# A change to a kernel

A Trainium2 kernel in raw Bass. Each change is traced through the code before it is run; then its result is given, and at the end why.

## The inputs

From the reference program:

~~~python
kernel_name = 'mk_conv_preact_d4_conv_nchw2048_r4_3a6150'
~~~

The reference program's inputs, by name, type and shape:

~~~text
x: float32 [4, 512, 16, 16]
L0_conv_w1: float32 [64, 512]
L0_conv_b1: float32 [64]
L0_conv_w2: float32 [64, 512]
L0_conv_b2: float32 [64]
L0_conv_w3: float32 [512, 512]
L0_conv_b3: float32 [512]
L0_conv_alpha: float32 [1]
L1_conv_conv_w: float32 [512, 512, 1, 9]
L1_conv_conv_b: float32 [512]
L1_conv_prelu_a: float32 []
L2_conv_w1: float32 [64, 512]
L2_conv_b1: float32 [64]
L2_conv_w2: float32 [64, 512]
L2_conv_b2: float32 [64]
L2_conv_w3: float32 [512, 512]
L2_conv_b3: float32 [512]
L2_conv_alpha: float32 [1]
L3_conv_W: float32 [512, 512, 9, 1]
L3_conv_b: float32 [512]
~~~

## The kernel

This version passes the check below. Parts that the changes do not touch are left out, as marked.

~~~python
from contextlib import ExitStack
import concourse.bass as bass
from concourse import mybir
from concourse.alu_op_type import AluOpType as ALU
F32 = mybir.dt.float32
BF16 = mybir.dt.bfloat16
ACT = mybir.ActivationFunctionType
AX_X = mybir.AxisListType.X
P = 128
N = 4
C = 512
K = C // P
T = 16
POS = T * T
PC = POS // P
D = C // 8
G = 32
CG = C // G
COLS = N * T
NC = N * K
# ... lines 21 to 29 stand in the diff
ORDER = [(0, 0), (0, 1), (0, 2), (1, 0), (1, 1), (2, 0), (2, 1), (3, 0), (3, 1),
         (1, 2), (2, 2), (3, 2), (0, 3), (1, 3), (2, 3), (3, 3)]
class NormSems:
    def __init__(self, sem, l):
        self.stats = sem(f"stats_ready{l}")
        if l == 2:
            self.halves = sem("half_stats_ready")
# ... lines 37 to 43 left out
        self.rstd = sem(f"rstd_ready{l}")
        self.neg = sem(f"mean_negated{l}")
        self.done = sem(f"norm_ready{l}")
class AttentionSems:
# ... lines 48 to 55 stand in the diff
        self.r_ready = sem(f"r_ready{l}")
        self.s_mm = sem(f"s_mm{l}")
# ... lines 58 to 61 left out
        self.pt_copied = sem(f"pt_copied{l}")
        self.o_mm = sem(f"o_mm{l}")
# ... lines 64 to 71 stand in the diff
    def __init__(self, sem, l):
        units = range(K)
        self.scaled = sem(f"first_state_scaled{l}")
        self.bias = sem(f"input_bias{l}")
        self.inb = sem(f"inputs_ready{l}")
        self.early = sem(f"first_inputs_ready{l}")
        self.y = [sem(f"products_done{l}_{u}") for u in units]
        if l == 1:
            self.sloped = [sem(f"sloped_branch_ready_{u}") for u in units]
            self.summed = [sem(f"first_products_summed_{u}") for u in units]
# ... lines 82 to 84 left out
        self.state = [sem(f"state_ready{l}_{u}") for u in units]
        self.taken = sem(f"state_taken{l}")
        self.last_in = sem(f"last_input{l}")
        self.result = sem(f"last_strip_done{l}")
def preact_stack(nc, a):
    with ExitStack() as ctx:
        def sb(name, shape, dt=F32):
            return ctx.enter_context(nc.sbuf_tensor(name, shape, dt))
        def sem(name):
            return ctx.enter_context(nc.semaphore(name))
        banks = ctx.enter_context(nc.psum_tensor("banks", [P, 8, 512], F32))
        bank = [banks[:, b] for b in range(8)]
        scores = banks.rearrange("p b c -> p (b c)")[:, 512 - POS:512 + POS]
        x0 = sb("x0", [P, N, K, POS])
        xT = sb("xT", [P, N, PC, C])
        par = sb("par", [P, NPAR])
        ident = sb("ident", [P, P])
        gavg = sb("gavg", [P, P])
        gavg4 = sb("gavg4", [P, P])
        centre = sb("centre", [P, 2, P])
# ... lines 105 to 111 stand in the diff
        dev = sb("dev", [P, NC, SETS])
        dev2 = sb("dev2", [P, NC, SETS])
# ... lines 114 to 122 left out
        rstd = sb("rstd", [P, NC])
        gneg = sb("gneg", [P, NC])
        nmr = sb("nmr", [P, NC])
# ... lines 126 to 132 stand in the diff
        probT = sb("probT", [P, PC, POS])
        mx = sb("mx", [P, PC])
        nmx = sb("nmx", [P, PC])
        rsum = sb("rsum", [P, PC])
        rrec = sb("rrec", [P, PC])
        rel = sb("rel", [P, K, POS])
        rx = sb("rx", [P, K, POS])
        shift = sb("shift", [P, NC])
        shifted = sb("shifted", [P, K, POS])
        state = sb("state", [P, 2, K, COLS])
        inb = sb("inb", [P, T, K, COLS])
        sloped = sb("sloped", [P, K, COLS])
        share = sb("share", [P, 2, K, COLS])
        rest = sb("rest", [P, K, COLS])
        negb = sb("negb", [P, K])
        bmr = sb("bmr", [P, NC])
        oma = sb("oma", [P, 1])
        sign = sb("sign", [P, 1])
        signal = sb("signal", [P, 2])
        signb = sb("signb", [P, K])
        bent = sb("bent", [P, K])
        s_half = [sem(f"first_image_loaded{h}") for h in range(2)]
        s_x = [None] + [sem(f"x_loaded{n}") for n in range(1, N)]
        s_xT = [sem(f"xT_loaded{n}") for n in range(N)]
        s_shift = sem("shift_ready")
# ... lines 158 to 167 left out
        s_out = sem("out_stored")
        norm = [NormSems(sem, l) for l in range(4)]
# ... lines 170 to 186 stand in the diff
        by_vector = {0: 3, 2: 2}
        def centred(l, r):
# ... lines 189 to 191 left out
        def images(engine, image):
            image(0, 0, first=True)
            with engine.Fori(0, (N - 2) // 2) as pair:
# ... lines 195 to 200 stand in the diff
        @block.sync
        def _(sp):
            sp.dma_start(x0[:, 0, 0:K // 2], a["x"][:, 0, 0:K // 2]).then_inc(s_half[0], 16)
            sp.dma_start(centre[:], a["centre"]).then_inc(s_gavg, 16)
            sp.dma_start(gavg[:], a["gavg"]).then_inc(s_gavg, 16)
            sp.dma_start(par[:], a["par"]).then_inc(s_small, 16)
            sp.dma_start(ident[:], a["ident"]).then_inc(s_small, 16)
            sp.dma_start(w3[0][:], a["w3_0"]).then_inc(s_w3[0], 16)
            for n in range(1, N):
                sp.dma_start(x0[:, n], a["x"][:, n]).then_inc(s_x[n], 16)
# ... lines 211 to 220 left out
            for p in range(2):
                sp.wait_ge(scan[3].result, (p + 1) * K // 2)
                ks = slice(p * K // 2, (p + 1) * K // 2)
# ... lines 224 to 226 left out
        def _(pe):
            def keep_warm(count, b):
                for _ in range(count):
                    nc.tensor.matmul(bank[b], zeros[:, 0:P], zeros[:], start=True, stop=True)
            def group_means(l, r):
                s = norm[l]
                c0, c1 = norm_rounds(l)[r]
                if in_halves(l, r):
                    pe.wait_ge(s.halves, 2 * K)
                    pe.wait_ge(s_gavg4, 1)
                    nc.tensor.matmul(bank[4][:, 0:K * 2 * SETS], gavg4[:], st4[:, :, :, 1],
                                     start=True, stop=True).then_inc(s.mean, 1)
                    return
                pe.wait_ge(s.stats, c1 if l != 2 else c1 - K)
                nc.tensor.matmul(bank[4][:, 0:(c1 - c0) * SETS], gavg[:], st[:, c0:c1, :, 1],
                                 start=True, stop=True).then_inc(s.mean, 1)
            def group_variances(l, r):
                s = norm[l]
                c0, c1 = norm_rounds(l)[r]
                pe.wait_ge(s.vadd, r + 1)
                if in_halves(l, r):
                    nc.tensor.matmul(bank[5][:, 0:K * 2 * SETS], gavg4[:], vadd4[:], start=True, stop=True)\
                        .then_inc(s.var, 1)
                    return
                nc.tensor.matmul(bank[5][:, 0:(c1 - c0) * SETS], gavg[:], vadd[:, c0:c1],
                                 start=True, stop=True).then_inc(s.var, 1)
            def set_deviations(l, r):
                s = norm[l]
                c0, c1 = norm_rounds(l)[r]
# ... lines 256 to 261 left out
            def summed_variances(l, r):
                s = norm[l]
                c0, c1 = norm_rounds(l)[r]
# ... lines 265 to 269 left out
            def attention(l):
# ... lines 271 to 275 left out
                def relu_branch(xn_s, m, done, ks=range(K)):
                    for k in ks:
                        mm = nc.tensor.matmul(bank[2 + m // 2][:, m % 2 * POS:(m % 2 + 1) * POS],
                                              w3[l][:, k, m * P:(m + 1) * P], xn_s[:, k],
                                              start=(k == 0), stop=(k == K - 1))
                    if done:
                        mm.then_inc(s.a_mm, 1)
                if l == 0:
                    pe.wait_ge(s_small, 32)
                def image(n, h, first=False, last=False):
                    for k in range(K):
                        pe.wait_ge(s.xn_ready, n * K + k + 1)
                        mm = nc.tensor.matmul(bank[1][:, 0:POS], w12[l][:, k], xn[h][:, k],
# ... lines 289 to 307 stand in the diff
                    for ic in range(PC):
                        rows = slice(ic * D, (ic + 1) * D)
# ... lines 310 to 325 stand in the diff
                        for ic in range(PC):
# ... lines 327 to 352 stand in the diff
                for j, (k, m) in enumerate(ORDER):
                    first = all(o[1] != m for o in ORDER[:j])
# ... lines 355 to 357 left out
                    if k not in seen:
                        pe.wait_ge(s.state[k], q + 1)
                        seen.add(k)
                    for c in range(0, P, TILE):
                        mm = nc.tensor.matmul(
# ... lines 363 to 366 left out
            def clear_banks():
                pe.wait_ge(norm[1].gvar, 2)
                for b in range(K, 2 * K):
                    mm = nc.tensor.matmul(bank[b][:, 0:COLS], zeros[:, 0:P], zeros[:, 0:COLS],
                                          start=True, stop=True, skip_group_check=True)
                mm.then_inc(scan[1].cleared, 1)
# ... lines 373 to 379 left out
            def relu_scan():
                pe.wait_ge(s_wc[3], 16)
                with pe.Fori(0, T - 1) as i:
# ... lines 383 to 388 stand in the diff
                    group_means(l, r)
                    keep_warm(WARM_MEANS[l], WARM_BANK[l])
                    summed_variances(l, r)
                else:
                    group_means(l, r)
                    keep_warm(WARM_MEANS[l], WARM_BANK[l])
# ... lines 395 to 407 left out
        def _(act):
            act.dma_start(x0[:, 0, K // 2:], a["x"][:, 0, K // 2:]).then_inc(s_half[1], 16)
            act.dma_start(w12[0][:], a["w12_0"]).then_inc(s_w12[0], 16)
            def attention(l, b12, b3):
                s = att[l]
                def image(n, h, first=False, last=False):
                    act.wait_ge(s.e_mm, n + 1)
                    for rows in (slice(0, D), slice(D, 2 * D)):
                        nc.scalar.activation(e1[rows], bank[1][0:D, 0:POS], ACT.Relu,
# ... lines 417 to 425 stand in the diff
                                             bias=nmx[:, ic:ic + 1], accum_out=rsum[:, ic:ic + 1])\
                            .then_inc(s.exp_done, 1)
                    def normalise_next():
                        act.wait_ge(norm[l].done, 2)
                        for k in range(K):
                            src, dst = image_in(l, n + 1)[:, k], xn[1 - h][:, k]
                            if l == 2:
                                dst = dst.rearrange("p (t j) -> p t j", t=T)
                            c = (n + 1) * K + k
                            nc.scalar.activation(dst, src, ACT.Identity, bias=nmr[:, bass.ds(c, 1)],
                                                 scale=rstd[:, bass.ds(c, 1)]).then_inc(s.xn_ready, 1)
                    for m in range(K):
                        if m == 0:
                            act.wait_ge(s.a_mm, n * 2 + 1)
                        if m == 2:
                            act.wait_ge(s.pt_mm, n * PC + 1)
                            nc.scalar.copy(by_rows(l, probT[:, 0]), in_order(l, bank[1][:, 0:POS])).then_inc(s.pt_copied, 1)
                            if not last and not first:
                                normalise_next()
                            act.wait_ge(s.a_mm, n * 2 + 2)
                        nc.scalar.activation(rel[:, m], bank[2 + m // 2][:, m % 2 * POS:(m % 2 + 1) * POS],
                                             ACT.Relu, bias=par[:, b3 + m:b3 + m + 1]).then_inc(s.r_ready, 1)
# ... lines 448 to 461 stand in the diff
                s = scan[1]
                if isinstance(q, int) and q == 1:
                    act.wait_ge(s.cleared, 1)
                elif not (isinstance(q, int) and q == 0):
                    for k in range(K):
                        act.wait_ge(s.state[k], q)
                if not (isinstance(q, int) and q == 0):
                    nc.scalar.copy(banks[:, K * h:K * h + K, 0:COLS], inb[:, t]).then_inc(s.seeded, 1)
                nc.scalar.activation(share[:, h], inb[:, t], ACT.Identity, scale=oma[:, 0:1]).then_inc(s.share, 1)
# ... lines 471 to 482 stand in the diff
                        step_inputs(i * 2 + EARLY - 1 + h, i * 2 + EARLY + h, h)
                step_inputs(T - 2, T - 1, 0)
                act.wait_ge(s.taken, T - 1)
                step_inputs(T - 1, T - 2, 1)
                with act.Fori(0, (T - 4) // 2) as i:
                    last = i * -2 + (T - 3)
                    for h in range(2):
                        step_inputs(i * 2 + T + h, last + -h, h)
                step_inputs(2 * T - 4, 1, 0)
                act.wait_ge(s.last_in, 1)
                step_inputs(2 * T - 3, 0, 1)
            act.wait_ge(s_zeros, 1)
            nc.scalar.activation(warm[:], zeros[:, 0:1], ACT.Exp)
# ... lines 496 to 503 stand in the diff
            def link(ins):
                chain[0] += 1
                ins.then_inc(s_dve, 1)
                dve.wait_ge(s_dve, chain[0])
            def column_stats(l, n, k, src):
                nc.vector.bn_stats(st[:, n * K + k].rearrange("p a b -> p (a b)"), src).then_inc(norm[l].stats, 1)
# ... lines 510 to 525 stand in the diff
                nc.vector.tensor_scalar(svar4[:], st4[:, :, :, 2], 2 * SETS / POS, EPS, ALU.mult, ALU.add)\
                    .then_inc(s_dve, 1)
                chain[0] += 1
                dve.wait_ge(s.mean, r + 1)
                link(nc.vector.reduce_sum(gmean[:, 0:K], bank[4][:, 0:K * 2 * SETS]
# ... lines 531 to 534 left out
                nc.vector.tensor_tensor(vadd4[:], svar4[:], dev42[:], ALU.add).then_inc(s.vadd, 1)
                nc.vector.tensor_scalar(gneg[:, 0:K], gmean[:, 0:K], -1.0, None, ALU.mult).then_inc(s.neg, 1)
            def set_variances(l, r):
                s = norm[l]
                c0, c1 = norm_rounds(l)[r]
                if in_halves(l, r):
                    half_variances(l, r)
                    return
                dve.wait_ge(s.stats, c1 if l != 2 else c1 - K)
                if centred(l, r):
                    nc.vector.tensor_scalar(svar[:, c0:c1], st[:, c0:c1, :, 2], SETS / POS, EPS, ALU.mult, ALU.add)\
                        .then_inc(s.svar, 1)
                    deviations = bank[7][:, 0:(c1 - c0) * SETS].rearrange("p (c s) -> p c s", s=SETS)
                    dve.wait_ge(s.dev, 1)
                    link(nc.vector.tensor_copy(dev[:, c0:c1], deviations))
                    nc.vector.tensor_tensor(dev2[:, c0:c1], dev[:, c0:c1], dev[:, c0:c1], ALU.mult).then_inc(s.vadd, 1)
                    dve.wait_ge(s.mean, r + 1)
                    link(nc.vector.reduce_sum(gmean[:, c0:c1], bank[4][:, 0:(c1 - c0) * SETS]
                                              .rearrange("p (c s) -> p c s", s=SETS), AX_X))
                    nc.vector.tensor_scalar(gneg[:, c0:c1], gmean[:, c0:c1], -1.0, None, ALU.mult).then_inc(s.neg, 1)
                    return
                nc.vector.tensor_scalar(svar[:, c0:c1], st[:, c0:c1, :, 2], SETS / POS, EPS, ALU.mult, ALU.add)\
                    .then_inc(s_dve, 1)
                chain[0] += 1
                dve.wait_ge(s.mean, r + 1)
                link(nc.vector.reduce_sum(gmean[:, c0:c1], bank[4][:, 0:(c1 - c0) * SETS]
                                          .rearrange("p (c s) -> p c s", s=SETS), AX_X))
                link(nc.vector.tensor_tensor(dev[:, c0:c1], st[:, c0:c1, :, 1],
                                             gmean[:, c0:c1].unsqueeze(2).to_broadcast([P, c1 - c0, SETS]),
                                             ALU.subtract))
                link(nc.vector.tensor_tensor(dev2[:, c0:c1], dev[:, c0:c1], dev[:, c0:c1], ALU.mult))
                nc.vector.tensor_tensor(vadd[:, c0:c1], svar[:, c0:c1], dev2[:, c0:c1], ALU.add).then_inc(s.vadd, 1)
                nc.vector.tensor_scalar(gneg[:, c0:c1], gmean[:, c0:c1], -1.0, None, ALU.mult).then_inc(s.neg, 1)
            def variances(l, r):
                s = norm[l]
                c0, c1 = norm_rounds(l)[r]
# ... lines 571 to 577 left out
            def normalise_first(l):
                for k in range(K):
                    dve.wait_ge(norm[l].rstd, k * 2 // K + 1)
                    dst = xn[0][:, k]
                    if l == 2:
                        dst = dst.rearrange("p (t j) -> p t j", t=T)
                    nc.vector.tensor_scalar(dst, image_in(l, 0)[:, k], gmean[:, k:k + 1], rstd[:, k:k + 1],
                                            ALU.subtract, ALU.mult).then_inc(att[l].xn_ready, 1)
# ... lines 586 to 605 stand in the diff
                    dve.wait_ge(s.exp_done, (n + 1) * PC)
                    nc.vector.reciprocal(rrec[:], rsum[:]).then_inc(s.chain, 1)
                    dve.wait_ge(s.chain, n * 2 + 2)
                    for ic in range(PC):
# ... lines 610 to 631 stand in the diff
                    nc.vector.tensor_copy(by_rows(l, probT[:, 1]), in_order(l, bank[0][:, 0:POS])).then_inc(s.pt_copied, 1)
                    for m in range(2, by_vector[l] if last else K):
                        add_residual(m)
                    for m in range(K):
                        dve.wait_ge(s.o_mm, n * K + m + 1)
                        if last and m >= by_vector[l]:
                            dve.wait_ge(s.rx_pool, m - by_vector[l] + 1)
# ... lines 639 to 666 stand in the diff
                place = slice((N - 1) * T, COLS)
                for ks in (range(K // 2), range(K // 2, K)):
# ... lines 669 to 680 stand in the diff
                nc.vector.tensor_tensor(inb[:, 1:EARLY, :, place], inb[:, 1:EARLY, :, place],
                                        cb.unsqueeze(1).unsqueeze(3).to_broadcast([P, EARLY - 1, K, T]), ALU.add)\
                    .then_inc(s.early, 1)
                def product(k, h):
# ... lines 685 to 696 stand in the diff
                def prelu_sum(q, t, h, k):
                    dve.wait_ge(s.y[k], q + 1)
                    nc.vector.tensor_tensor(rest[:, k], product(k, h), inb[:, t, k], ALU.add).then_inc(s.summed[k], 1)
                def prelu_sloped(q, t, h, k):
                    if isinstance(q, int) and q == 0:
                        dve.wait_ge(s.summed[k], 1)
                    else:
                        dve.wait_ge(s.y[k], q + 1)
                    nc.vector.scalar_tensor_tensor(sloped[:, k], summed(q, k, h), par[:, PA_1:PA_1 + 1],
# ... lines 706 to 713 stand in the diff
                        relu_state(q, t, h, k)
# ... lines 715 to 746 left out
                with dve.Fori(0, (T - 4) // 2) as i:
                    last = i * -2 + (T - 3)
# ... lines 749 to 763 left out
            def signed_constants():
                dve.wait_ge(s_dve, chain[0])
                nc.vector.tensor_scalar(signb[:], par[:, CB_1:CB_1 + K], sign[:, 0:1], None, ALU.mult).then_inc(s_dve, 1)
                chain[0] += 1
                for i, al in enumerate((AL_0, AL_2)):
                    nc.vector.tensor_scalar(signal[:, i:i + 1], par[:, al:al + 1], sign[:, 0:1], None, ALU.mult)\
                        .then_inc(s_dve, 1)
                    chain[0] += 1
                dve.wait_ge(s_dve, chain[0])
# ... lines 773 to 784 stand in the diff
                        half_stats(0, (k,))
                set_variances(l, 0)
                if l == 0:
                    signs()
                variances(l, 0)
# ... lines 790 to 810 stand in the diff
                return signb[:] if l == 1 else par[:, CB_3:CB_3 + K]
            def input_bias(l, r, c0, c1):
                pool.wait_ge(norm[l].done, r + 1)
                nc.gpsimd.tensor_tensor(bmr[:, c0:c1].rearrange("p (n k) -> p n k", k=K),
                                        nmr[:, c0:c1].rearrange("p (n k) -> p n k", k=K),
                                        layer_bias(l).unsqueeze(1).to_broadcast([P, (c1 - c0) // K, K]), ALU.add)\
                    .then_inc(scan[l].bias, 1)
            def inverse_std(l):
                s = norm[l]
                done = 0
                for r, (c0, c1) in enumerate(norm_rounds(l)):
                    width = K // 2 if c1 - c0 == K else c1 - c0
                    pool.wait_ge(s.gvar, r + 1)
                    for c in range(c0, c1, width):
                        nc.gpsimd.tensor_tensor(rstd[:, c:c + width], gvar[:, c:c + width], mhalf[:, c:c + width],
                                                ALU.pow).then_inc(s.rstd, 1)
                        done += 1
                    pool.wait_ge(s.neg, r + 1)
                    pool.wait_ge(s.rstd, done)
                    nc.gpsimd.tensor_tensor(nmr[:, c0:c1], gneg[:, c0:c1], rstd[:, c0:c1], ALU.mult)\
                        .then_inc(s.done, 1)
                    if l in scan:
# ... lines 833 to 866 stand in the diff
                    pool.wait_ge(s.state[u], 1)
                pool.wait_ge(s.early, K + 1)
                if l == 1:
# ... lines 870 to 876 stand in the diff
                        for u in units:
                            pool.wait_ge(s.state[u], t + 1)
                        nc.gpsimd.tensor_tensor(inb[:, t], state[:, 1 - h], bias, ALU.add).then_inc(s.taken, 1)
# ... lines 880 to 886 stand in the diff
                    for h in range(2):
                        add_state(i * 2 + T + h, last + -h, h)
            def signed_weights():
                pool.wait_ge(s_sign, 1)
                for w, loaded, done in ((w12[2], s_w12[2], s_signed12), (w3[2], s_w3[2], s_signed3)):
                    pool.wait_ge(loaded, 16)
                    for k in range(K):
                        nc.gpsimd.tensor_tensor(w[:, k], w[:, k], sign[:, 0:1].to_broadcast([P, w.shape[2]]), ALU.mult)\
                            .then_inc(done, 1)
            pool.wait_ge(s_mhalf, 1)
# ... lines 897 to 906 stand in the diff
    from concourse.bass_utils import run_bass_kernel_spmd
# ... lines 908 to 913 left out
        return np.repeat(np.asarray(v).reshape(1, 1), P, axis=0)
    i = {k: np.asarray(v) for k, v in inputs.items()}
    par = np.concatenate(
# ... lines 917 to 945 left out
~~~

## The check

Each version is built for the chip and then run in the instruction-level simulator with its race detector on. The run must end, and the outputs must be finite and agree with the reference within bounds. A version can fail by a data race, a semaphore race, a deadlock, NaN or inf, wrong values, a read of memory that it has not written, or a refusal by the build. The simulator fills memory that was never written with NaN and refuses most reads of bytes that still belong to an earlier tile.

## Change 1, to the kernel above

~~~diff
--- before.py
+++ after.py
@@ -21,9 +21,9 @@
 EPS = 1e-5
 B12_0, B3_0, AL_0, CB_1, PA_1, B12_2, B3_2, AL_2, CB_3, NPAR = 0, 1, 5, 6, 10, 11, 12, 16, 17, 21
 SETS = 2
-WARM_STATS = [13, 4, 9, 4]
-WARM_MEANS = [1, 1, 3, 1]
-WARM_VARIANCES = [7, 5, 6, 5]
+WARM_STATS = [13, 5, 0, 5]
+WARM_MEANS = [1, 1, 0, 1]
+WARM_VARIANCES = [7, 6, 4, 7]
 WARM_BANK = [3, 3, 3, 3]
 EARLY = 3
 TILE = 64
@@ -48,8 +48,8 @@
     def __init__(self, sem, l):
         self.xn_ready = sem(f"xn_ready{l}")
         if l == 2:
-            self.xnT_mm = sem("xnT_mm")
-            self.xnT_copied = sem("xnT_copied")
+            self.xT_mm = sem("xT_mm")
+            self.xT_copied = sem("xT_copied")
         self.e_mm = sem(f"e_mm{l}")
         self.e_ready = sem(f"e_ready{l}")
         self.a_mm = sem(f"a_mm{l}")
@@ -64,8 +64,7 @@
         self.rx_done = sem(f"rx_done{l}")
         self.rx_half = sem(f"rx_started_by_gpsimd{l}")
         self.rx_pool = sem(f"rx_done_by_gpsimd{l}")
-        if l == 0:
-            self.shifted = sem("shifted_input")
+        self.shifted = sem(f"shifted_input{l}")
         self.x_done = sem(f"x_done{l}")
         self.chain = sem(f"softmax_chain{l}")
 class ScanSems:
@@ -105,7 +104,7 @@
         w12 = {l: sb(f"w12_{l}", [P, K, 2 * D]) for l in (0, 2)}
         w3 = {l: sb(f"w3_{l}", [P, K, C]) for l in (0, 2)}
         wc = {l: sb(f"wc_{l}", [P, K, C]) for l in (1, 3)}
-        xw = sb("xw", [P, T, K, COLS])
+        xw = sb("xw", [P, N, K, POS])
         xh = sb("xh", [P, T, K, COLS])
         st = sb("st", [P, NC, SETS, 3])
         svar = sb("svar", [P, NC, SETS])
@@ -126,7 +125,6 @@
         zeros = sb("zeros", [P, 512], BF16)
         warm = sb("warm", [P, 1])
         xn = [sb(f"xn{s}", [P, K, POS]) for s in range(2)]
-        xnT = sb("xnT", [P, PC, C])
         e1 = sb("e1", [2 * D, POS])
         e2 = sb("e2", [2 * D, POS])
         prob = sb("prob", [P, PC, POS])
@@ -170,17 +168,19 @@
         att = {l: AttentionSems(sem, l) for l in (0, 2)}
         scan = {l: ScanSems(sem, l) for l in (1, 3)}
         s_dve = sem("vector_chain")
-        image_rows = {0: xw, 2: xh}
+        strips = {1: xw.rearrange("p n k (t j) -> p t k n j", j=T), 3: xh.rearrange("p t k (n j) -> p t k n j", n=N)}
+        def by_image(v):
+            return v.rearrange("p k (n j) -> p k n j", n=N)
         def image_in(l, n):
             if l == 0:
                 return x0[:, n]
-            return xw.rearrange("p w k (n h) -> p n k w h", n=N)[:, n]
+            return xw.rearrange("p n k (w h) -> p n k w h", h=T)[:, n]
         def by_rows(l, v):
             return v if l == 0 else v.rearrange("p (h w) -> p w h", w=T)
         def in_order(l, v):
             return v if l == 0 else v.rearrange("p (w h) -> p w h", h=T)
         def image_out(l, n):
-            return image_rows[l].rearrange("p t k (n j) -> p n k t j", n=N)[:, n]
+            return strips[l + 1].rearrange("p t k n j -> p n k t j")[:, n]
         def norm_rounds(l):
             first = K if l in (0, 2) else NC - K
             return [(0, first), (first, NC)]
@@ -195,6 +195,9 @@
                 image(pair * 2 + 1, 1)
                 image(pair * 2 + 2, 0)
             image(N - 1, 1, last=True)
+        turns = [(pc, n) for pc in reversed(range(PC)) for n in range(N)]
+        def turn_bank(g):
+            return bank[(0, 1, 2, 3, 6, 7, 0, 2)[g]]
         def o_bank(m):
             return bank[(4, 7, 5, 6)[m]][:, 0:POS]
         block = ctx.enter_context(nc.Block())
@@ -289,19 +292,13 @@
                                               start=(k == 0), stop=(k == K - 1))
                     mm.then_inc(s.e_mm, 1)
                     if not first:
-                        pe.wait_ge(s.x_done, n * K)
-                    if l == 2:
-                        for pc in range(PC):
-                            for k in range(K):
-                                mm = nc.tensor.transpose(bank[6 + pc][:, k * P:(k + 1) * P],
-                                                         xn[h][:, k, pc * P:(pc + 1) * P], ident[:])
-                            mm.then_inc(s.xnT_mm, 1)
+                        pe.wait_ge(s.r_ready, n * K)
                     if first:
                         if l == 0:
                             pe.wait_ge(s_w3[l], 16)
                         else:
                             pe.wait_ge(s_signed3, K)
-                    ahead = 1 if l == 0 else 0
+                    ahead = 1
                     relu_branch(xn[h], 0, False)
                     relu_branch(xn[h], 1, False, range(ahead))
                     pe.wait_ge(s.e_ready, (n + 1) * 4)
@@ -310,16 +307,18 @@
                         mm = nc.tensor.matmul(scores[:, ic * POS:(ic + 1) * POS],
                                               e1[rows, ic * P:(ic + 1) * P], e2[rows], start=True, stop=True)
                     mm.then_inc(s.s_mm, 1)
-                    if first:
+                    if first and l == 2:
                         group_means(l, 1)
                     if last:
                         group_means(l + 1, 0)
                     relu_branch(xn[h], 1, True, range(ahead, K))
-                    if first:
+                    if first and l == 2:
                         group_variances(l, 1)
                     if last:
                         group_variances(l + 1, 0)
                     relu_branch(xn[h], 2, False)
+                    if first and l == 0:
+                        group_means(l, 1)
                     relu_branch(xn[h], 3, False, range(ahead))
                     pe.wait_ge(s.p_ready, (n + 1) * PC)
                     for jc in range(PC):
@@ -327,26 +326,40 @@
                             mm = nc.tensor.transpose(bank[1 - jc][:, ic * P:(ic + 1) * P],
                                                      prob[:, ic, jc * P:(jc + 1) * P], ident[:])
                         mm.then_inc(s.pt_mm, 1)
+                    if first and l == 0:
+                        group_variances(l, 1)
                     relu_branch(xn[h], 3, True, range(ahead, K))
                     if l == 0:
                         pe.wait_ge(s_xT[n], 16)
                     else:
-                        pe.wait_ge(s.xnT_copied, (n + 1) * PC)
+                        pe.wait_ge(s.xT_copied, N + n + 1)
                     pe.wait_ge(s.pt_copied, (n + 1) * PC)
-                    by_position = xT[:, n] if l == 0 else xnT
+                    if not first:
+                        pe.wait_ge(s.x_done, n * K)
+                    by_position = xT[:, n]
                     for m in range(K):
                         for jc in range(PC):
                             mm = nc.tensor.matmul(o_bank(m),
                                                   by_position[:, jc, m * P:(m + 1) * P], probT[:, jc],
                                                   start=(jc == 0), stop=(jc == PC - 1))
                         mm.then_inc(s.o_mm, 1)
-                        if m == 1:
-                            pe.wait_ge(s.r_ready, (n + 1) * K)
-                if l == 0:
-                    for n in range(N):
-                        image(n, n % 2, first=n == 0, last=n == N - 1)
-                else:
-                    images(pe, image)
+                for n in range(N):
+                    image(n, n % 2, first=n == 0, last=n == N - 1)
+            def turn(gs):
+                s = att[2]
+                for g in gs:
+                    pc, n = turns[g]
+                    if pc == 1:
+                        pe.wait_ge(scan[1].taken, T + T // 2)
+                    else:
+                        pe.wait_ge(scan[1].taken, 2 * T - 2)
+                        pe.wait_ge(scan[1].result, K)
+                    if g >= 6:
+                        pe.wait_ge(s.xT_copied, (1, 3)[g - 6])
+                    for k in range(K):
+                        mm = nc.tensor.transpose(turn_bank(g)[:, k * P:(k + 1) * P],
+                                                 xw[:, n, k, pc * P:(pc + 1) * P], ident[:])
+                    mm.then_inc(s.xT_mm, 1)
             def scan_step(l, q, h, seeded):
                 s = scan[l]
                 seen = set()
@@ -383,6 +396,17 @@
                     for h in range(2):
                         scan_step(3, i * 2 + h, h, False)
             def critical_norm(l, r):
+                if l == 2:
+                    turn(range(0, 4))
+                    group_means(l, r)
+                    turn(range(4, 6))
+                    group_variances(l, r)
+                    turn(range(6, 8))
+                    pe.wait_ge(att[2].xT_copied, 4)
+                    keep_warm(WARM_VARIANCES[l], WARM_BANK[l])
+                    return
+                if l:
+                    pe.wait_ge(att[l - 1].r_ready, N * K)
                 keep_warm(WARM_STATS[l], WARM_BANK[l])
                 if centred(l, r):
                     set_deviations(l, r)
@@ -417,9 +441,6 @@
                                              bias=par[0:D, b12:b12 + 1]).then_inc(s.e_ready, 1)
                         nc.scalar.activation(e2[rows], bank[1][D:2 * D, 0:POS], ACT.Relu,
                                              bias=par[D:2 * D, b12:b12 + 1]).then_inc(s.e_ready, 1)
-                    if l == 2:
-                        act.wait_ge(s.xnT_mm, n * PC + 1)
-                        nc.scalar.copy(xnT[:, 0], bank[6]).then_inc(s.xnT_copied, 1)
                     act.wait_ge(s.nmx_ready, n + 1)
                     for ic in range(PC):
                         nc.scalar.activation(prob[:, ic], scores[:, ic * POS:(ic + 1) * POS], ACT.Exp,
@@ -448,14 +469,14 @@
                     if first:
                         normalise_next()
                     if last:
-                        scan_inputs(l + 1, image_rows[l], 0, range(N - 1), 1)
+                        scan_inputs(l + 1, 0, range(N - 1), 1)
                 images(act, image)
-            def scan_inputs(l, xr, r, ns, t0, ks=range(K)):
+            def scan_inputs(l, r, ns, t0, ks=range(K)):
                 act.wait_ge(scan[l].bias, r + 1)
                 for n in ns:
                     for k in ks:
                         c = n * K + k
-                        nc.scalar.activation(inb[:, t0:, k, n * T:(n + 1) * T], xr[:, t0:, k, n * T:(n + 1) * T],
+                        nc.scalar.activation(inb[:, t0:, k, n * T:(n + 1) * T], strips[l][:, t0:, k, n],
                                              ACT.Identity, bias=bmr[:, c:c + 1], scale=rstd[:, c:c + 1])\
                             .then_inc(scan[l].inb, 1)
             def step_inputs(q, t, h):
@@ -471,12 +492,12 @@
             def prelu_inputs():
                 s = scan[1]
                 act.wait_ge(s_sign, 1)
-                scan_inputs(1, xw, 1, (N - 1,), EARLY, range(K // 2))
+                scan_inputs(1, 1, (N - 1,), EARLY, range(K // 2))
                 act.wait_ge(s.inb, NC - K)
                 act.wait_ge(s.early, K + 1)
                 step_inputs(0, 1, 0)
                 step_inputs(1, 2, 1)
-                scan_inputs(1, xw, 1, (N - 1,), EARLY, range(K // 2, K))
+                scan_inputs(1, 1, (N - 1,), EARLY, range(K // 2, K))
                 act.wait_ge(s.inb, NC)
                 with act.Fori(0, (T - 1 - EARLY) // 2) as i:
                     for h in range(2):
@@ -496,8 +517,11 @@
             act.wait_ge(s_small, 32)
             attention(0, B12_0, B3_0)
             prelu_inputs()
+            for g, (pc, n) in enumerate(turns):
+                act.wait_ge(att[2].xT_mm, g + 1)
+                nc.scalar.copy(xT[:, n, pc], turn_bank(g)).then_inc(att[2].xT_copied, 1)
             attention(2, B12_2, B3_2)
-            scan_inputs(3, xh, 1, (N - 1,), EARLY)
+            scan_inputs(3, 1, (N - 1,), EARLY)
         @block.vector
         def _(dve):
             chain = [0]
@@ -510,16 +534,17 @@
             def image_stats(l, n):
                 for k in range(K):
                     if l == 0:
+                        if n and k == 0:
+                            dve.wait_ge(s_x[n], 16)
                         if n == 0 and k % (K // 2) == 0:
                             dve.wait_ge(s_half[k // (K // 2)], 16)
                         column_stats(0, n, k, x0[:, n, k])
                     else:
-                        column_stats(2, n, k, xw[:, :, k, n * T:(n + 1) * T])
+                        column_stats(2, n, k, xw[:, n, k])
             def half_stats(h, ks):
-                strips = slice(h * T // 2, (h + 1) * T // 2)
                 for k in ks:
                     nc.vector.bn_stats(st4[:, k, h * SETS:(h + 1) * SETS].rearrange("p a b -> p (a b)"),
-                                       xw[:, strips, k, 0:T]).then_inc(norm[2].halves, 1)
+                                       xw[:, 0, k, h * P:(h + 1) * P]).then_inc(norm[2].halves, 1)
             def half_variances(l, r):
                 s = norm[l]
                 dve.wait_ge(s.halves, 2 * K)
@@ -586,20 +611,27 @@
             def attention(l, alpha):
                 s = att[l]
                 def image(n, h, first=False, last=False):
-                    if l == 0:
-                        dve.wait_ge(s_shift, 1 if first else 2)
+                    def shifted_input():
+                        dve.wait_ge(s_shift, (1 if first else 2) + l)
                         for m in range(K):
-                            nc.vector.tensor_scalar(shifted[:, m], x0[:, n, m], shift[:, bass.ds(n * K + m, 1)],
-                                                    sign[:, 0:1], ALU.add, ALU.mult).then_inc(s.shifted, 1)
-                    if l == 2:
-                        dve.wait_ge(s.xnT_mm, n * PC + 2)
-                        nc.vector.tensor_copy(xnT[:, 1], bank[7]).then_inc(s.xnT_copied, 1)
+                            moved = shift[:, bass.ds(n * K + m, 1)]
+                            if l == 0:
+                                nc.vector.tensor_scalar(shifted[:, m], x0[:, n, m], moved, sign[:, 0:1],
+                                                        ALU.add, ALU.mult).then_inc(s.shifted, 1)
+                            else:
+                                nc.vector.tensor_scalar(in_order(l, shifted[:, m]), image_in(l, n)[:, m],
+                                                        sign[:, 0:1], moved, ALU.mult, ALU.add)\
+                                    .then_inc(s.shifted, 1)
+                    if not first:
+                        shifted_input()
                     dve.wait_ge(s.s_mm, n + 1)
                     nc.vector.reduce_max(mx[:], scores.rearrange("p (c j) -> p c j", c=PC), AX_X)\
                         .then_inc(s.chain, 1)
                     dve.wait_ge(s.chain, n * 2 + 1)
                     nc.vector.tensor_scalar(nmx[:], mx[:], -1.0, None, ALU.mult).then_inc(s.nmx_ready, 1)
-                    if first:
+                    if first and l == 0:
+                        image_stats(l, N - 1)
+                    if first and l == 2:
                         set_variances(l, 1)
                     if last:
                         set_variances(l + 1, 0)
@@ -610,22 +642,22 @@
                         nc.vector.tensor_scalar(prob[:, ic], prob[:, ic], rrec[:, ic:ic + 1],
                                                 alpha, ALU.mult, ALU.mult)\
                             .then_inc(s.p_ready, 1)
+                    if first and l == 0:
+                        set_variances(l, 1)
                     if first:
                         variances(l, 1)
+                        shifted_input()
                     if last:
                         variances(l + 1, 0)
                     def add_residual(m):
                         dve.wait_ge(s.r_ready, n * K + m + 1)
-                        dst, r, x = rx[:, m], rel[:, m], image_in(l, n)[:, m]
-                        if l == 2:
-                            dst, r = by_rows(l, dst), r.rearrange("p (w h) -> p w h", h=T)
+                        dve.wait_ge(s.shifted, n * K + m + 1)
                         if l == 0:
-                            dve.wait_ge(s.shifted, n * K + m + 1)
-                            nc.vector.scalar_tensor_tensor(dst, r, sign[:, 0:1], shifted[:, m], ALU.mult, ALU.add)\
-                                .then_inc(s.rx_done, 1)
+                            nc.vector.scalar_tensor_tensor(rx[:, m], rel[:, m], sign[:, 0:1], shifted[:, m],
+                                                           ALU.mult, ALU.add).then_inc(s.rx_done, 1)
                         else:
-                            nc.vector.scalar_tensor_tensor(dst, x, sign[:, 0:1], r, ALU.mult, ALU.add)\
-                                .then_inc(s.rx_done, 1)
+                            nc.vector.tensor_tensor(by_rows(l, rx[:, m]), in_order(l, rel[:, m]),
+                                                    in_order(l, shifted[:, m]), ALU.add).then_inc(s.rx_done, 1)
                     add_residual(0)
                     add_residual(1)
                     dve.wait_ge(s.pt_mm, n * PC + 2)
@@ -639,28 +671,26 @@
                         else:
                             dve.wait_ge(s.rx_done, n * K + m + 1)
                         o, r = (v.rearrange("p (t j) -> p t j", t=T) for v in (o_bank(m), rx[:, m]))
-                        if l == 0:
-                            nc.vector.scalar_tensor_tensor(image_out(l, n)[:, m], o, rstd[:, bass.ds(n * K + m, 1)],
-                                                           r, ALU.mult, ALU.add).then_inc(s.x_done, 1)
-                        else:
-                            nc.vector.tensor_tensor(image_out(l, n)[:, m], o, r, ALU.add).then_inc(s.x_done, 1)
+                        nc.vector.scalar_tensor_tensor(image_out(l, n)[:, m], o, rstd[:, bass.ds(n * K + m, 1)],
+                                                       r, ALU.mult, ALU.add).then_inc(s.x_done, 1)
                         dve.wait_ge(s.x_done, n * K + m + 1)
                         column_stats(l + 1, n, m, image_out(l, n)[:, m])
                 images(dve, image)
             def strip(v):
-                return v[:, :, 0:(N - 1) * T].rearrange("p k (n j) -> p k n j", j=T)
+                return by_image(v)[:, :, 0:N - 1]
             def wide(v):
                 return v[:, 0:(N - 1) * K].rearrange("p (n k) -> p k n", k=K).unsqueeze(3)\
                     .to_broadcast([P, K, N - 1, T])
-            def last_norm(l, xr):
+            def last_norm(l):
                 set_variances(l, 1)
                 dve.wait_ge(norm[l].done, 1)
-                nc.vector.tensor_tensor(strip(rest), strip(xr[:, 0]), wide(rstd), ALU.mult).then_inc(scan[l].scaled, 1)
+                nc.vector.tensor_tensor(strip(rest), strips[l][:, 0][:, :, 0:N - 1], wide(rstd), ALU.mult).then_inc(scan[l].scaled, 1)
                 variances(l, 1)
                 dve.wait_ge(scan[l].scaled, 1)
                 nc.vector.tensor_tensor(strip(state[:, 0]), strip(rest), wide(nmr), ALU.add)
-            def scan_layer(l, xr, cb):
+            def scan_layer(l, cb):
                 s = scan[l]
+                xr = strips[l]
                 if l == 3:
                     nc.vector.tensor_scalar(negb[:], par[:, CB_3:CB_3 + K], -1.0, None, ALU.mult).then_inc(s_dve, 1)
                     chain[0] += 1
@@ -669,12 +699,12 @@
                     dve.wait_ge(norm[l].rstd, 1 + ks[-1] * 2 // K + 1)
                     for k in ks:
                         c = (N - 1) * K + k
-                        mm = nc.vector.tensor_scalar(state[:, 0, k, place], xr[:, 0, k, place],
+                        mm = nc.vector.tensor_scalar(state[:, 0, k, place], xr[:, 0, k, N - 1],
                                                      gmean[:, c:c + 1], rstd[:, c:c + 1], ALU.subtract, ALU.mult)
                         mm.then_inc(s.state[k], 1)
                     for k in ks:
                         c = (N - 1) * K + k
-                        nc.vector.tensor_scalar(inb[:, 1:EARLY, k, place], xr[:, 1:EARLY, k, place],
+                        nc.vector.tensor_scalar(inb[:, 1:EARLY, k, place], xr[:, 1:EARLY, k, N - 1],
                                                 gmean[:, c:c + 1], rstd[:, c:c + 1], ALU.subtract, ALU.mult)\
                             .then_inc(s.early, 1)
                 dve.wait_ge(s.early, K)
@@ -685,12 +715,14 @@
                     return bank[K * h + k][:, 0:COLS]
                 def is_last(q):
                     return isinstance(q, int) and q == 2 * T - 3
-                def new_state(q, h):
-                    return xr[:, 0] if is_last(q) else state[:, 1 - h]
+                def new_state(q, h, k):
+                    return xr[:, 0, k] if is_last(q) else state[:, 1 - h, k]
+                def like_new(q, v):
+                    return v.rearrange("p (n j) -> p n j", n=N) if is_last(q) else v
                 def relu_state(q, t, h, k):
                     dve.wait_ge(s.y[k], q + 1)
-                    nc.vector.scalar_tensor_tensor(new_state(q, h)[:, k], product(k, h), negb[:, k:k + 1],
-                                                   inb[:, t, k], ALU.max, ALU.add)\
+                    nc.vector.scalar_tensor_tensor(new_state(q, h, k), like_new(q, product(k, h)), negb[:, k:k + 1],
+                                                   like_new(q, inb[:, t, k]), ALU.max, ALU.add)\
                         .then_inc(s.result if is_last(q) else s.state[k], 1)
                 def summed(q, k, h):
                     return rest[:, k] if isinstance(q, int) and q == 0 else product(k, h)
@@ -706,8 +738,8 @@
                                                    share[:, h, k], ALU.mult, ALU.add).then_inc(s.sloped[k], 1)
                 def prelu_state(q, t, h, k):
                     dve.wait_ge(s.sloped[k], q + 1)
-                    nc.vector.scalar_tensor_tensor(new_state(q, h)[:, k], sloped[:, k], bent[:, k:k + 1],
-                                                   summed(q, k, h), ALU.add, ALU.max)\
+                    nc.vector.scalar_tensor_tensor(new_state(q, h, k), like_new(q, sloped[:, k]), bent[:, k:k + 1],
+                                                   like_new(q, summed(q, k, h)), ALU.add, ALU.max)\
                         .then_inc(s.result if is_last(q) else s.state[k], 1)
                 def relu_step(q, t, h):
                     for k in range(K):
@@ -773,12 +805,8 @@
                 nc.vector.tensor_scalar(bent[:], signb[:], oma[:, 0:1], -1.0, ALU.mult, ALU.mult).then_inc(s_sign, 1)
                 dve.wait_ge(s_sign, 1)
             def first_image(l):
-                def stats(n):
-                    if l == 0 and n:
-                        dve.wait_ge(s_x[n], 16)
-                    image_stats(l, n)
                 if l == 0:
-                    stats(0)
+                    image_stats(l, 0)
                 else:
                     for k in range(K):
                         dve.wait_ge(scan[1].result, k + 1)
@@ -790,21 +818,21 @@
                 if l == 0:
                     signed_constants()
                 if l == 2:
-                    stats(1)
+                    image_stats(l, 1)
                 normalise_first(l)
-                for n in range(1 if l == 0 else 2, N):
-                    stats(n)
+                for n in (1, 2) if l == 0 else (2, 3):
+                    image_stats(l, n)
             nc.vector.memset(zeros[:], 0.0).then_inc(s_zeros, 1)
             nc.vector.memset(mhalf[:], -0.5).then_inc(s_mhalf, 1)
             first_image(0)
             attention(0, signal[:, 0:1])
-            last_norm(1, xw)
-            scan_layer(1, xw, signb[:])
+            last_norm(1)
+            scan_layer(1, signb[:])
             dve.wait_ge(scan[1].taken, 2 * T - 2)
             first_image(2)
             attention(2, signal[:, 1:2])
-            last_norm(3, xh)
-            scan_layer(3, xh, par[:, CB_3:CB_3 + K])
+            last_norm(3)
+            scan_layer(3, par[:, CB_3:CB_3 + K])
         @block.gpsimd
         def _(pool):
             def layer_bias(l):
@@ -833,34 +861,31 @@
                         input_bias(l, r, c0, c1)
                         if r == 0:
                             last_residuals(l - 1)
-                    if l == 0:
+                    if l in att:
                         pool.wait_ge(s_small, 32)
                         pool.wait_ge(s.done, r + 1)
-                        nc.gpsimd.tensor_tensor(shift[:, c0:c1], nmr[:, c0:c1],
-                                                par[:, AL_0:AL_0 + 1].to_broadcast([P, c1 - c0]), ALU.mult)\
-                            .then_inc(s_shift, 1)
+                        alpha = par[:, AL_0:AL_0 + 1] if l == 0 else signal[:, 1:2]
+                        nc.gpsimd.tensor_tensor(shift[:, c0:c1], nmr[:, c0:c1], alpha.to_broadcast([P, c1 - c0]),
+                                                ALU.mult).then_inc(s_shift, 1)
             def last_residuals(l):
                 s = att[l]
                 n = N - 1
-                dsts = [rx[:, m] if l == 0 else by_rows(l, rx[:, m]) for m in range(K)]
-                chunks = range(by_vector[l], K)
-                if l == 2:
-                    pool.wait_ge(s.x_done, n * K)
-                    for m in chunks:
-                        nc.gpsimd.tensor_tensor(dsts[m], image_in(l, n)[:, m],
-                                                sign[:, 0:1].unsqueeze(2).to_broadcast([P, T, T]), ALU.mult)\
-                            .then_inc(s.rx_half, 1)
-                for i, m in enumerate(chunks):
+                for i, m in enumerate(range(by_vector[l], K)):
                     pool.wait_ge(s.r_ready, n * K + m + 1)
                     if l == 0:
-                        nc.gpsimd.tensor_tensor(dsts[m], rel[:, m], sign[:, 0:1].to_broadcast([P, POS]), ALU.mult)\
+                        nc.gpsimd.tensor_tensor(rx[:, m], rel[:, m], sign[:, 0:1].to_broadcast([P, POS]), ALU.mult)\
                             .then_inc(s.rx_half, 1)
-                        pool.wait_ge(s.shifted, n * K + m + 1)
-                    pool.wait_ge(s.rx_half, i + 1)
-                    other = shifted[:, m] if l == 0 else rel[:, m].rearrange("p (w h) -> p w h", h=T)
-                    nc.gpsimd.tensor_tensor(dsts[m], dsts[m], other, ALU.add).then_inc(s.rx_pool, 1)
-            def scan_layer(l, xr):
+                        pool.wait_ge(s.rx_half, i + 1)
+                    pool.wait_ge(s.shifted, n * K + m + 1)
+                    if l == 0:
+                        nc.gpsimd.tensor_tensor(rx[:, m], rx[:, m], shifted[:, m], ALU.add).then_inc(s.rx_pool, 1)
+                    else:
+                        pool.wait_ge(s.x_done, n * K)
+                        nc.gpsimd.tensor_tensor(by_rows(l, rx[:, m]), in_order(l, rel[:, m]),
+                                                in_order(l, shifted[:, m]), ALU.add).then_inc(s.rx_pool, 1)
+            def scan_layer(l):
                 s = scan[l]
+                xr = strips[l]
                 units = range(K)
                 bias = layer_bias(l).unsqueeze(2).to_broadcast([P, K, COLS])
                 for u in units:
@@ -870,7 +895,7 @@
                     pool.wait_ge(s.sloped[K - 1], 1)
                 nc.gpsimd.tensor_tensor(inb[:, 0], state[:, 0], bias, ALU.add).then_inc(s.taken, 1)
                 pool.wait_ge(s.taken, 1)
-                nc.gpsimd.tensor_tensor(inb[:, 0], inb[:, 0], xr[:, 0], ALU.add).then_inc(s.last_in, 1)
+                nc.gpsimd.tensor_tensor(by_image(inb[:, 0]), by_image(inb[:, 0]), xr[:, 0], ALU.add).then_inc(s.last_in, 1)
                 with pool.Fori(0, (T - 2) // 2) as i:
                     for h in range(2):
                         t = i * 2 + 1 + h
@@ -880,7 +905,7 @@
                 def add_state(j, t, h):
                     for u in units:
                         pool.wait_ge(s.state[u], j + 1)
-                    nc.gpsimd.tensor_tensor(xr[:, t], xr[:, t], state[:, h], ALU.add).then_inc(s.taken, 1)
+                    nc.gpsimd.tensor_tensor(xr[:, t], xr[:, t], by_image(state[:, h]), ALU.add).then_inc(s.taken, 1)
                 add_state(T - 1, T - 1, 1)
                 with pool.Fori(0, (T - 2) // 2) as i:
                     last = i * -2 + (T - 2)
@@ -897,10 +922,10 @@
             inverse_std(0)
             signed_weights()
             inverse_std(1)
-            scan_layer(1, xw)
+            scan_layer(1)
             inverse_std(2)
             inverse_std(3)
-            scan_layer(3, xh)
+            scan_layer(3)
 def kernel(**inputs):
     import numpy as np
     import concourse.bacc as bacc
~~~

### Trace

1. Hunks in order.
- WARM counts change.
- `xnT_mm`/`xnT_copied` become `xT_mm`/`xT_copied`; `shifted` now exists for both layers.
- `xw` becomes `[P, N, K, POS]`; `xnT` is dropped.
- `strips`, `by_image`, `turns`, `turn_bank` are new (banks 0,1,2,3,6,7,0,2).
- PE attention: the `x_done` wait moves below the relu branches, replaced by `r_ready`; the layer-0 statistics matmuls move; the loop is unrolled.
- PE `turn` and a new `critical_norm(2)` path are added.
- ACT gains eight copies from banks to `xT`.
- DVE: `shifted_input`, the residual, the `rstd` scale for layer 2, image-3 stats moved, `like_new`.
- Pool: `shift` for layer 2, `last_residuals`, strip views.

2. Layout. `strips[1]` is p t k n j over `xw` and `strips[3]` the same over `xh`. `strips[l][:, t0:, k, n]` is [P, T-t0, 16], against `inb[:, t0:, k, n*T:(n+1)*T]` of the same shape. `new_state` at q = 29 is [P,4,16], and `like_new` reshapes the product, the sloped branch and `inb` to 4 by 16. `by_image(state[:, h])` is p k n j, like `xr[:, t]`. Shapes agree.

3. Layer-2 algebra. `prob` is scaled by `signal[:, 1:2]`, so with raw x in `xT` the output is rstd*o + signal*nmr + sign*x + r. `shift` = nmr*`signal[:, 1:2]`; `shifted` = x*sign + shift; `rx` adds `rel`; the last op multiplies o by `rstd`. `shifted` and `rel` are in (w h) order and `rx` in (h w), as `probT` is. The values match. `s_shift` counts 1, 2, then 3, 4; waits of `(1 if first else 2) + l` ask for 1, 2, 3, 4. `signal` is written long before `norm[2].gvar`, on which Pool waits.

4. Did the removed early `x_done` wait protect `rel`? ACT writes `rel` of image n+1 only after `nmx_ready` n+2, issued by DVE after its whole image n, including the reads of `rel`. Closed by `act.wait_ge(s.nmx_ready, n + 1)`. Banks 2 and 3 are guarded by `pe.wait_ge(s.r_ready, n * K)`, and the o banks by the moved `x_done` wait. For the last image, `group_means(l + 1, 0)` writes bank 4: it waits for stats 12, each issued after the matching `x_done`, so image 2's o reads are over.

5. `rx` on Pool at layer 0: with the early wait gone, does `r_ready` 16 still imply that image 2's `rx[:, 3]` was consumed? `last_residuals(0)` runs after Pool met `norm[1].gvar` for round 0, which needs stats 12 and so `x_done` 12. It holds by that path. Layer 2 also waits `x_done` 12.

6. Layer-0 statistics move. DVE: `nmx_ready`, image-3 stats, `exp_done`, `p_ready`, `set_variances`. PE: `group_means` after relu branch 2 (needs stats 16), then `p_ready`, transposes, `group_variances` (needs `vadd`). DVE needs `mean` 2, already issued by PE. No cycle. Bank 5 is read by `variances` before the DVE `pt_copied` on which PE waits before o.

7. `turn` inputs. `taken` runs 1 (t=0 into `inb`), 2 to 15, 16 for t=15, then 31-t down to 30 for t=1. pc=1 covers t 8..15, complete at 23; the wait asks 24. pc=0 waits 30 and `result` 4, which covers t=0. Every byte is final.

8. `turn` banks on entry. g0..g3 write banks 0..3. Scan step q=29 waits every `state[k]` at 30, set by DVE after reading the q=28 products, so banks 0..3 are free. g4 and g5 use banks 6 and 7 after `result` 4, so q=29 reads are over. g6 reuses bank 0 after `xT_copied` 1 (g0), g7 bank 2 after 3 (g2). `keep_warm` on bank 3 follows `xT_copied` 4 (g3). All closed.

9. `turn` banks on exit. After g7, PE waits only `pe.wait_ge(att[2].xT_copied, 4)`. ACT still has to read g4 (bank 6), g5 (bank 7), g6 (bank 0) and g7 (bank 2). What does PE write next?
- Image 0 writes `bank[1][:, 0:POS]`; g1 is within the four counted. Safe.
- Then, since `first`, no `r_ready` wait; `s_signed3` comes from Pool long before.
- `relu_branch(xn[h], 0, False)` writes `bank[2 + m // 2]` = bank 2, columns 0..255, and branch 1 columns 256..511.
- Only afterwards comes `pe.wait_ge(s.e_ready, (n + 1) * 4)`, the first wait on an ACT event behind the eight copies.

10. Is there any other path from ACT's eighth copy to bank 2's write? The waits before it are `xn_ready` 1..4, incremented by DVE in `normalise_first(2)`, which waits `norm[2].rstd`, made by Pool after `gvar`. `group_variances` is issued before `turn(range(6, 8))`, so this chain does not even include g7. DVE waits on `xT_copied` nowhere, nor does Pool. The left-out lines at the head of `attention` are untouched by the change, and no printed wait orders the pair. ACT's `nc.scalar.copy(xT[:, n, pc], turn_bank(g))` for g=7 reads all 512 columns of bank 2, and PE overwrites them with `start=True`.

11. Is it only theoretical? ACT may lag: four 512-column copies remain, while PE has four warm matmuls and a DVE/Pool chain already started. Timing may leave the copy finished first, but no semaphore says so. The Trainium skill's PSUM page says hardware does not arbitrate when TensorE writes a bank another engine reads; semaphores must guard it by bank.

12. Other exits. Bank 0 (g6): scores are written after `e_ready`, behind all copies. Banks 6 and 7: o follows ACT's `pt_copied`, again behind the copies. Banks 4 and 5 hold no turn. Reads of `xT` wait `N + n + 1`, which covers both halves of image n.

13. Weighing. Values, counts and shapes hold; no deadlock appears. An unordered pair remains: ACT's copy of bank 2 for g=7 against PE's `relu_branch(xn[h], 0, False)` in layer 2's image 0. The forecast is a data race reported on that bank, with the reservation that timing could hide it from a detector looking only at overlap.

Verdict before the run: it fails with a data race (chance of passing: 17 in 100).

### Result

The version failed with a data race.

~~~text
PsumBankConflict: PSUM bank conflict (core 0): PE WRITE(banks) and the earlier Activation READ(banks) both use PSUM bank 2, partitions 0-31, and nothing orders them: the earlier instruction is Activation instruction #142 and engine PE is only synchronized with Activation instructions through #138.
Prior Instruction I-1096 : ACT TensorCopy wait:S[xT_mm]>=8 out=[dt.float32@xT_set+3072:[[4096, 128], [1, 512]]] in=[dt.float32@banks_set+1024:[[4096, 128], [1, 512]]]  update:S[xT_copied]++1
Current Instruction I-570 :  PE Matmult wait:S[w3_signed]>=4 out=[dt.float32@banks_set+1024:[[4096, 128], [1, 256]]] in=[dt.float32@xn0_set:[[1024, 128], [1, 256]], dt.float32@w3_2_set:[[2048, 128], [1, 128]]] start_tensor_calc=True stop_tensor_calc=False tile_size=(128, 128) tile_position=(0, 0) 
~~~

## Trying a fix

Step 9 found this fault. Activation #142 is the g = 7 copy, waiting for `xT_mm` 8 and reading all 512 columns of bank 2; #138 is the g = 3 copy, the last that `xT_copied` 4 covers. PE's conflicting write is the k = 0, m = 0 matmul of `relu_branch(xn[h], 0, False)`.

~~~diff
--- before.py
+++ after.py
@@ -299,4 +299,5 @@
                         else:
                             pe.wait_ge(s_signed3, K)
+                            pe.wait_ge(s.xT_copied, 2 * N)
                     ahead = 1
                     relu_branch(xn[h], 0, False)
~~~

The eight copies each add one to `xT_copied`, so 2 * N = 8 puts the g = 7 read before layer 2's first write to bank 2. All eight turns are issued before this wait, and the copies need only `xT_mm`, so no cycle forms. The e matmuls on bank 1 already follow g = 1, and later uses of banks 0, 6 and 7 come behind the wait. The remaining risk is a second fault in the rewritten layer 2 that this stop hid. Chance of passing: 85 in 100.

The patched version passed the check.

The run confirms that eight counted copies order the bank 2 pair and that the race detector finds no second fault; the patched version was not run on a chip. The patch cures the fault. It gives up the overlap of relu branch 0 and the first matmul of branch 1 with ACT's last copies. By the code, raising the 4 in `pe.wait_ge(att[2].xT_copied, 4)` to 8 would also order the pair, though this was not run; it would hold `keep_warm` and the first e matmuls too.

## Why change 1 failed

The deciding rule, from the message and the Trainium skill's PSUM page, is that two engines need ordering on one bank and quadrant. Before the change layer 2's transposes of `xn` went to `bank[6 + pc]` and those of `prob` to `bank[1 - jc]`, so no transposed data stood in bank 2. On a chip an overlap would raise `PSUM_COLLISION` and spoil the read, and a late copy would take overwritten data. Chip behaviour was not run.

The trace in hindsight. The forecast of a data race was right. Steps 9 and 10 decided it and hold: the first lists PE's writes after the counted four copies, the second finds no other path from the eighth. The doubt in steps 11 and 13, whether timing could hide the pair, is settled: the check objected to missing order. Step 10 set aside the left-out lines at the head of `attention`; the message confirms that no order came from them.

To carry over. When PSUM banks are lent to a batch of transposes that another engine drains, check for each bank that the next write is ordered after that bank's own last copy, by a copy count that includes it or by another chain of waits; a count that only covers earlier copies is not enough.
